# A change to a kernel

A Trainium2 kernel in raw Bass for eight cores. Each change is traced through the code before it is run; then its result is given, and at the end why.

## The inputs

From the reference program:

~~~python
kernel_name = 'mk_adaln_d1_jaxref_1024_23f766'
def setup_inputs(seed: int = 0):
    np.random.seed(seed)
    _w = jnp.asarray
    def _L0_attn_setup():
        import jax, jax.numpy as jnp
        import numpy as np
        DIM = 1024
        B, T = (4, 8192)
        key = jax.random.key(seed)
        ks = jax.random.split(key, 5)
        scale = 1.0 / np.sqrt(DIM)
        x = jax.random.normal(ks[0], (B, T, DIM), dtype=jnp.float32)
        w_in = jax.random.uniform(ks[1], (DIM, DIM), jnp.float32, -scale, scale)
        b_in = jax.random.uniform(ks[2], (DIM,), jnp.float32, -scale, scale)
        a = jnp.zeros((DIM,), jnp.float32)
        b = jnp.ones((DIM,), jnp.float32)
        w_out = jax.random.uniform(ks[3], (DIM, DIM), jnp.float32, -scale, scale)
        b_out = jax.random.uniform(ks[4], (DIM,), jnp.float32, -scale, scale)
        return {'x': x, 'w_in': w_in, 'b_in': b_in, 'a': a, 'b': b, 'w_out': w_out, 'b_out': b_out}
    _L0_attn_in = _L0_attn_setup()
    def _L0_ffn_setup():
        import jax, jax.numpy as jnp
        import numpy as np
        D_MODEL = 1024
        key = jax.random.key(seed)
        k_x, k_w, k_a1, k_a2 = jax.random.split(key, 4)
        x = jax.random.normal(k_x, (4, 2048, D_MODEL), dtype=jnp.float32)
        weight = jax.random.normal(k_w, (D_MODEL, D_MODEL), dtype=jnp.float32) * 0.02
        aux_weight1 = jax.random.normal(k_a1, (D_MODEL, D_MODEL), dtype=jnp.float32) * 0.02
        aux_weight2 = jax.random.normal(k_a2, (D_MODEL, D_MODEL), dtype=jnp.float32) * 0.02
        bias = jnp.zeros((D_MODEL,), dtype=jnp.float32)
        return {'x': x, 'weight': weight, 'aux_weight1': aux_weight1, 'aux_weight2': aux_weight2, 'bias': bias}
    _L0_ffn_in = _L0_ffn_setup()
    _L0_c = _w((lambda *s: np.random.randn(*s).astype(np.float32) * 0.05)(16, 1024))
    _L0_wmod = _w((lambda *s: np.random.randn(*s).astype(np.float32) * 0.05)(1024, 6 * 1024) * (1024 ** -0.5))
    _d = {
        "L0_attn_x": _L0_attn_in["x"],
        "L0_attn_w_in": _L0_attn_in["w_in"],
        "L0_attn_b_in": _L0_attn_in["b_in"],
        "L0_attn_a": _L0_attn_in["a"],
        "L0_attn_b": _L0_attn_in["b"],
        "L0_attn_w_out": _L0_attn_in["w_out"],
        "L0_attn_b_out": _L0_attn_in["b_out"],
        "L0_ffn_weight": _L0_ffn_in["weight"],
        "L0_ffn_aux_weight1": _L0_ffn_in["aux_weight1"],
        "L0_ffn_aux_weight2": _L0_ffn_in["aux_weight2"],
        "L0_ffn_bias": _L0_ffn_in["bias"],
        "L0_c": _L0_c,
        "L0_wmod": _L0_wmod,
    }
    _x0 = _d["L0_attn_x"]
    _d["L0_attn_x"] = jax.random.normal(jax.random.fold_in(jax.random.key(seed), 1), (16, 4096, 1024), dtype=_x0.dtype)
    del _x0
    return _d
~~~

## The kernel

This version passes the check below. Parts that the changes do not touch are left out, as marked.

~~~python
import contextlib
import numpy as np
import concourse.bass as bass
import concourse.mybir as mybir
from concourse.bass_utils import run_bass_kernel_spmd
F32 = mybir.dt.float32
BF16 = mybir.dt.bfloat16
AF = mybir.ActivationFunctionType
ALU = mybir.AluOpType
# ... lines 10 to 20 stand in the diff
O_SLOT = [0, 1, 2, 1, 0, 1, 2, 1]
W_AFTER = {3: 0, 4: 4, 5: 5, 6: 6, 7: 7, 8: 8, 9: 12}
O_AFTER = {3: 2, 4: 3, 5: 6, 6: 7, 7: 10}
W_QUAD = [0, 2, 3, 1, 0]
O_QUAD = [0, 2, 1, 3]
C_QUAD = [0, 2, 3, 1]
PREP_O = [0, 5, 6, 2, 1, 3, 4]
PREP_Q = [0, 3, 2, 3, 3, 0, 2]
# ... lines 29 to 38 stand in the diff
    return 2 * k + 3 if t == 3 and k + 2 < NCH else None
MOD_AFTER = {4: 0, 5: 1, 6: 2, 7: 3, 8: 4, 9: 5, 10: 6, 12: 7, 13: 8, 14: 9, 15: 10}
# ... lines 41 to 47 stand in the diff
    return 12 * n + 4 * i + m + 1
EV22, EV12, EV11 = 0, 1, 2
CP1, CP2, CP5 = 0, 1, 2
def build_program():
    nc = bass.Bass("TRN2", target_bir_lowering=False)
    x_h = nc.dram_tensor("x", [NCH, 4, 128, 4, 512], F32, kind="ExternalInput").ap()
    xt_h = nc.dram_tensor("xt", [NCH, 2, 128, 4, 1024], F32, kind="ExternalInput").ap()
# ... lines 55 to 63 left out
    out_h = nc.dram_tensor("out", [NCH, 4, 128, 4, 512], F32, kind="ExternalOutput").ap()
    ws_d = nc.dram_tensor("ws_d", [3, 7, 128, 2, 4, 512], BF16).ap()
    mr_d = nc.dram_tensor("mr_d", [2, 4, 512], F32).ap()
    with contextlib.ExitStack() as stp:
        def sb(name, shape, dt=F32):
            return stp.enter_context(nc.sbuf_tensor(name, shape, dt))
        def sem(name):
            return stp.enter_context(nc.semaphore(name))
        XA = sb("XA", [128, 4, 4, 512])
        YB = sb("YB", [128, 4, 4, 512])
        XC = sb("XC", [128, 4, 4, 512])
# ... lines 75 to 77 left out
        XR = sb("XR", [128, 4, 512])
        SQ = sb("SQ", [128, 2, 4, 512])
# ... lines 80 to 87 left out
        MOD = sb("MOD", [128, 48, 2])
# ... lines 89 to 95 left out
        Z = [stp.enter_context(nc.psum_tensor(f"z{i}", [128, 512], F32)) for i in range(4)]
        W = [stp.enter_context(nc.psum_tensor(f"w{i}", [128, 512], F32)) for i in range(4)]
        OST = [SS[:].rearrange("p a b c -> p (a b) c").bitcast(BF16),
               SQ[:, 0].bitcast(BF16)]
        WU = [XR[:, 0:2, :].rearrange("p a (b c) -> p (a b) c", c=128),
              XR[:, 2:4, :].rearrange("p a (b c) -> p (a b) c", c=128)]
# ... lines 102 to 128 left out
        s_ev = sem("s_ev")
        s_c21 = sem("s_c21")
        s_scan = sem("s_scan")
        s_tanh = sem("s_tanh")
        s_acc = [sem(f"s_acc{i}") for i in range(3)]
# ... lines 134 to 139 stand in the diff
        s_tk = sem("s_tk")
        s_sq = sem("s_sq")
        s_su = sem("s_su")
        s_stat = sem("s_stat")
        s_row = sem("s_row")
        s_b3 = sem("s_b3")
        s_b4 = sem("s_b4")
        s_vr = sem("s_vr")
        s_sd = sem("s_sd")
        s_rs = sem("s_rs")
# ... lines 150 to 164 stand in the diff
            return NCH - 1 if l == LN_LAST else (l - 2) // 2
        def xt_buf(K, h):
            return 1 if K < 2 else h
# ... lines 168 to 174 stand in the diff
                return 0 if k == 0 else 2 * k - 1
            return LN_LAST if k == NCH - 1 else 2 * k + 2
        def res_scale(n, i, m):
            t, k = SEQ[n]
# ... lines 179 to 182 left out
            if t == 2:
                return MOD[:, 16 + ct, b:b + 1], GAB[:, ct, b:b + 1]
            return 1.0, vecs[:, 4, ct:ct + 1]
        def md_bank(g):
            if g < 11:
                p = [q for q in MOD_AFTER if MOD_AFTER[q] == g][0]
                return Z[2:4] if p % 4 in (2, 3) else W[2:4]
            return Z[2:4] if g in MOD_GAP else W[2:4]
        def x2_ready(eng, k, i):
            if i == 3:
                eng.wait_ge(s_add, k + 1)
            else:
                eng.wait_ge(s_acc[i], 16 * (k + 1))
        def sync_program(sy):
            def raw_load(j):
                if j >= 3:
                    sy.wait_ge(s_wlo, j - 2)
                src = (a1_h if j < 5 else wt_h)[W_QUAD[j % 5]]
                sy.dma_start(out=SV[:, j % 3], in_=src).then_inc(s_rw[j % 3], 16)
            def prep_out(w, e):
                z = 7 * w + e
                sy.wait_ge(s_plo, z + 1)
                sy.dma_start(out=ws_d[w, PREP_O[e]].rearrange("p h k c -> p (h k c)"),
                             in_=OST[z % 2].rearrange("p a c -> p (a c)")
                             ).then_inc(s_po[z % 2], 16)
            def weight_load(q):
                if q >= 7 * NG:
                    return
                n, o = q // 7, q % 7
                g = SEQ[n][0] - 1
                if q < 3:
                    sy.wait_ge(s_mm, 4 * (13 + q) + 4)
                else:
                    sy.wait_ge(s_mm, mm_cnt((q - 3) // 7, (q - 3) % 7, 3))
                if o == 0 and SEQ[n][1] == 0:
                    zl = 7 * g + 6
# ... lines 219 to 224 stand in the diff
                else:
                    sy.wait_ge(s_add, k)
                sy.dma_start(out=XR[:], in_=x_h[k, RES_Q[3]]).then_inc(s_xr, 16)
            def xt_load(K, b, h):
                L = 4 * K + 2 * b + h
                if K < 2:
                    if L:
                        sy.wait_ge(s_tk, 4 * L)
                else:
                    sy.wait_ge(s_tk, 4 * (L - 1))
                    sy.wait_ge(s_su, 4 * (K - 1))
                    sy.wait_ge(s_po[1], 16 * 10)
                u = xt_buf(K, h)
                sy.dma_start(out=SQ[:, u].rearrange("p a c -> p (a c)"),
                             in_=xt_h[K, b, :, 2 * h:2 * h + 2].rearrange("p i c -> p (i c)")
                             ).then_inc(s_xt[u], 16)
# ... lines 241 to 247 stand in the diff
            raw_load(0)
            sy.dma_start(out=YB[:, 0], in_=a2_h[0]).then_inc(s_yq[0], 16)
            raw_load(1)
            sy.dma_start(out=YB[:, 2], in_=a2_h[2]).then_inc(s_yq[2], 16)
            raw_load(2)
            sy.dma_start(out=YB[:, 1], in_=a2_h[1]).then_inc(s_yq[1], 16)
            sy.dma_start(out=YB[:, 3], in_=a2_h[3]).then_inc(s_yq[3], 16)
            raw_load(3)
            for q in (0, 3, 2, 1):
                sy.dma_start(out=XA[:, q], in_=win_h[q]).then_inc(s_xq[q], 16)
            raw_load(4)
            xt_load(0, 0, 0)
            for i, q in ((0, 0), (1, 2), (2, 1)):
                sy.wait_ge(s_olo, i + 1)
                sy.dma_start(out=YB[:, q], in_=wout_h[q]).then_inc(s_yq[q], 16)
# ... lines 263 to 268 left out
            sy.wait_ge(s_olo, 4)
            sy.dma_start(out=YB[:, 3], in_=wout_h[3]).then_inc(s_yq[3], 16)
# ... lines 271 to 276 left out
            sy.wait_ge(s_plo, 7)
            for q in RES_Q:
                sy.dma_start(out=XA[:, q], in_=x_h[0, q]).then_inc(s_xq[q], 16)
# ... lines 280 to 287 left out
            for n, (t, k) in enumerate(SEQ):
                pt = SEQ[n - 1][0] if n else 0
                for o in range(7):
                    weight_load(7 * n + o + 3)
                    if n == 0 and o < 4:
                        prep_out(2, 2 * o)
# ... lines 294 to 302 stand in the diff
                        if o in (3, 4):
                            xt_load(k + 1, 0, o - 3)
                    if t == 3 and ln_ahead(n) is not None:
                        if o in (2, 3):
                            xt_load(k + 2, 1, o - 2)
                    if t == 1 and o == 5 and k + 1 < NCH:
                        sy.wait_ge(s_lo, 7 * n + 7)
                        for q in RES_Q:
                            sy.dma_start(out=XA[:, q], in_=x_h[k + 1, q]).then_inc(s_xq[q], 16)
                    if t == 2:
                        if o == 2:
# ... lines 314 to 326 stand in the diff
                    gp.wait_ge(s_md, u // 2)
                gp.dma_start(out=WU[u % 2], in_=wmod_h[u]).then_inc(s_mu[u % 2], 16)
            def spread(l):
                gp.wait_ge(s_rs, l + 1)
                if of_x(l):
                    gp.dma_start(out=mr_d[l % 2].rearrange("j (p i) -> p j i", i=4),
                                 in_=NT[:]).then_inc(s_b3, 16)
                else:
                    gp.dma_start(out=mr_d[l % 2].rearrange("j (g c) -> g j c", c=128),
                                 in_=SS[0:128:32, 0, 0, :].rearrange("p (j c) -> p j c", c=128)
                                 ).then_inc(s_b3, 16)
                gp.wait_ge(s_b3, 16 * (l + 1))
                if l == 0:
                    gp.wait_ge(s_po[0], 16 * 7)
                elif of_x(l):
                    gp.wait_ge(s_ap, 4 * l)
                gp.dma_start(out=SS[:].rearrange("p a b c -> p (a b) c"),
                             in_=mr_d[l % 2].partition_broadcast(128)).then_inc(s_b4, 16)
            def add_x(n, i):
                k = SEQ[n][1]
                if i == 2:
# ... lines 348 to 360 stand in the diff
            spread(0)
            for u in range(16, 48):
                mod_load(u)
            for n, (t, k) in enumerate(SEQ):
                if n == 1:
                    gp.wait_ge(s_po[0], 16 * 11)
                    spread(1)
                if ln_early(n) is not None and n > 1:
# ... lines 369 to 375 stand in the diff
                        add_out(n, 1)
                        spread(ln_ahead(n))
                        add_out(n, 2)
                        add_out(n, 3)
# ... lines 380 to 387 stand in the diff
                for kk in range(4):
                    te.matmul(ps[:], WR[:, wslot, 0, kk, c], OR[:, oslot, 0, kk, :],
                              start=(first and kk == 0), stop=False, skip_group_check=True)
                    te.matmul(ps[:], WR[:, wslot, 0, kk, c], OR[:, oslot, 1, kk, :],
                              start=False, stop=False, skip_group_check=True)
                for kk in range(4):
                    mm = te.matmul(ps[:], WR[:, wslot, 1, kk, c], OR[:, oslot, 0, kk, :],
# ... lines 395 to 415 left out
            def stats(l, ps):
                te.wait_ge(s_su, 4 * chunk_of(l) + 4)
                for j in range(4):
                    c = slice(128 * j, 128 * j + 128)
                    for g in range(4):
                        mm = te.matmul(ps[32 * g:32 * g + 32, c], ones[:],
                                       SS[:, j // 2, j % 2, 128 * g:128 * g + 128],
                                       start=True, stop=True)
                mm.then_inc(s_stat, 1)
# ... lines 425 to 427 left out
            for p in range(16):
                te.wait_ge(s_wlo, SW[p] + 1)
                te.wait_ge(s_olo, SO[p] + 1)
                bank = Z if p % 4 < 2 else W
# ... lines 432 to 444 left out
            for n, (t, k) in enumerate(SEQ):
                le = ln_early(n)
                for o in range(7):
# ... lines 448 to 450 left out
                    for m in range(4):
# ... lines 452 to 460 left out
                        elif o == 1:
                            te.wait_ge(s_cp, ev_cnt(n, CP1, m))
                        elif o == 2:
                            if n == 0:
                                te.wait_ge(s_gev, 28 + m + 1)
                            else:
                                te.wait_ge(s_ev, ev_cnt(n - 1, EV11, m))
                            if m == 2 and n < 2:
                                te.wait_ge(s_mde, (14, 24)[n])
                            if m == 3 and n < 2:
# ... lines 471 to 478 stand in the diff
                            te.wait_ge(s_cp, ev_cnt(n, CP5, m))
                        elif o == 5:
                            te.wait_ge(s_ev, ev_cnt(n, EV22, m))
                        else:
                            te.wait_ge(s_ev, ev_cnt(n, EV12, m))
                        block((W if o in (2, 4, 6) else Z)[m], q % 3, q % 3, m, o in (0, 2, 6))
# ... lines 485 to 488 left out
                        if n == 1 and (o, m) in MOD_G2:
                            te.wait_ge(s_ev, ev_cnt(0, EV11, 3))
# ... lines 491 to 493 left out
                        if o == 2 and m == 1 and le is not None and n > 1:
                            te.wait_ge(s_ev, ev_cnt(n - 1, EV11, 3))
                            stats(le, W[3])
                if n == 0:
# ... lines 498 to 506 stand in the diff
                inst.then_inc(s_dv, 1)
                own[0] += 1
# ... lines 509 to 514 left out
            def o_lo(i):
                src = (YB if i < 4 else XC)[:, O_QUAD[i % 4]]
# ... lines 517 to 519 left out
            def prep_lo(w, e):
                z = 7 * w + e
                R = (XA, YB, YB)[w]
                ve.wait_ge(s_phi, z + 1)
                if e == 1:
                    ve.scalar_tensor_tensor(prep_dst(z, 1),
                                            R[:, PREP_Q[e]], -1.0, prep_dst(z, 0),
                                            ALU.mult, ALU.subtract).then_inc(s_plo, 1)
# ... lines 528 to 530 left out
            def prep_s(w, i):
                R = (XA, YB, YB)[w]
                if i == 0:
# ... lines 534 to 537 left out
                    ve.tensor_tensor(R[:, 3], R[:, 1], R[:, 3], ALU.add).then_inc(s_pc, 1)
                elif i == 1:
                    ve.tensor_tensor(R[:, 3], R[:, 3], R[:, 0], ALU.subtract).then_inc(s_pc, 1)
                elif i == 2:
# ... lines 542 to 550 left out
            def traw(n, i):
                X = src_of(n)
                t, k = SEQ[n]
# ... lines 554 to 557 left out
                if i == 0:
                    if n:
                        ve.wait_ge(s_ev, ev_cnt(n - 1, EV22, 3))
                    ve.tensor_tensor(SV[:, 2], X[:, 1], X[:, 0], ALU.subtract).then_inc(s_t, 1)
                elif i == 1:
                    ve.wait_ge(s_lo, 7 * n + 1)
                    ve.wait_ge(s_t, 4 * n + 1)
                    ve.tensor_tensor(X[:, 0], X[:, 3], SV[:, 2], ALU.subtract).then_inc(s_t, 1)
                elif i == 2:
                    ve.tensor_tensor(X[:, 1], X[:, 3], X[:, 1], ALU.subtract).then_inc(s_t, 1)
                else:
                    ve.tensor_tensor(X[:, 0], X[:, 0], X[:, 2], ALU.subtract).then_inc(s_t, 1)
            def evict(n, e):
                t, k = SEQ[n]
                i = (0, 1, 3)[e]
                ps = (Z, W, W)[e]
# ... lines 574 to 589 stand in the diff
                k = SEQ[n][1]
                q = RES_Q[i]
                if i == 2:
                    ve.wait_ge(s_c21, 4 * n + 4)
                else:
                    ve.wait_ge(s_ev, ev_cnt(n, (EV22, EV12, None, EV11)[i], 3))
# ... lines 596 to 599 left out
                for m in range(4):
                    ct = 4 * (q // 2) + m
                    last = ve.tensor_tensor_scan(
                        YB[:, q, m], avs[:, ct:ct + 1].broadcast_to([128, 512]),
                        YB[:, q, m], CAR[:, q, m], ALU.mult, ALU.add)
                mark(last)
                settle()
                ve.tensor_copy(CAR[:, q], YB[:, q, :, 511:512]).then_inc(s_scan, 1)
            def add(n):
# ... lines 609 to 616 stand in the diff
                q = RES_Q[i]
                b = q % 2
                sq = SQ[:, i % 2]
                x2_ready(ve, j, i)
                if j or i:
                    ve.wait_ge(s_su, 4 * j + i)
                ve.tensor_tensor(TT[:], X[:, q, 0:2], X[:, q, 2:4], ALU.add)
                ve.wait_ge(s_sq, 4 * j + i + 1)
                mark(ve.tensor_tensor(sq[:, 0:2], sq[:, 0:2], sq[:, 2:4], ALU.add))
                settle()
                if i % 2 == 0:
                    ve.tensor_tensor(SS[:, 0, b], TT[:, 0], TT[:, 1], ALU.add)
                    ve.tensor_tensor(SS[:, 1, b], sq[:, 0], sq[:, 1], ALU.add).then_inc(s_su, 1)
                else:
                    ve.tensor_tensor(TT[:, 0], TT[:, 0], TT[:, 1], ALU.add)
                    mark(ve.tensor_tensor(sq[:, 0], sq[:, 0], sq[:, 1], ALU.add))
                    settle()
                    ve.tensor_tensor(SS[:, 0, b], SS[:, 0, b], TT[:, 0], ALU.add)
                    ve.tensor_tensor(SS[:, 1, b], SS[:, 1, b], sq[:, 0], ALU.add).then_inc(s_su, 1)
            def moments(l):
                if of_x(l):
                    return NT[:, 0:2], NT[:, 2:4], VR[:]
                return SS[:, 0, 0, 0:256], SS[:, 0, 0, 256:512], SS[:, 0, 1, 0:256]
            def variance(l):
                M, E, V = moments(l)
                if of_x(l):
                    ve.wait_ge(s_tk, 16 * chunk_of(l) + 16)
                else:
                    ve.wait_ge(s_row, chunk_of(l) + 1)
                mark(ve.tensor_tensor(V, M, M, ALU.mult))
                settle()
                ve.scalar_tensor_tensor(V, E, 1e-5, V, ALU.add, ALU.subtract).then_inc(s_vr, 1)
            def rstd(l):
                M, E, V = moments(l)
                ve.wait_ge(s_sd, l + 1)
                ve.reciprocal(E, V).then_inc(s_rs, 1)
            def apply(l, i):
                X = ln_src(l)
                q = APPLY_Q[i]
                b = q % 2
                if i == 0:
# ... lines 658 to 666 stand in the diff
                settle()
                ve.tensor_tensor(X[:, q], X[:, q],
                                 SS[:, 1, b].unsqueeze(1).broadcast_to([128, 4, 512]),
                                 ALU.mult).then_inc(s_ap, 1)
            def plus_one(v):
                ve.tensor_scalar_add(MOD[:, 8 * v:8 * v + 8, :], MOD[:, 8 * v:8 * v + 8, :],
                                     1.0).then_inc(s_modv, 1)
            def clamp(v):
                g = MOD[:, 8 * v:8 * v + 8, :]
                mark(ve.tensor_single_scalar(MSK[:], g, 0.0, ALU.is_ge))
                settle()
                mark(ve.tensor_scalar(SGN[:], MSK[:], 2.0, -1.0, ALU.mult, ALU.add))
                settle()
                mark(ve.tensor_tensor(MSK[:], g, SGN[:], ALU.mult))
# ... lines 681 to 683 left out
                ve.tensor_tensor(g, MSK[:], SGN[:], ALU.mult).then_inc(s_modv, 1)
# ... lines 685 to 692 left out
            ve.tensor_tensor(bb[:], vecs[:, 1], vecs[:, 2], ALU.mult)
# ... lines 694 to 726 left out
            variance(0)
            rstd(0)
            o_lo(7)
            w_lo(9)
            apply(0, 0)
            ve.wait_ge(s_mde, 8)
            plus_one(1)
            for i in range(1, 4):
                apply(0, i)
# ... lines 736 to 739 left out
            for n, (t, k) in enumerate(SEQ):
                pt = SEQ[n - 1][0] if n else 0
                late_in = n - 1 in LATE
                late = n in LATE
                nx = not late and n + 1 < NG
                le = ln_early(n)
                ll = LN_LAST if k == NCH - 1 else 2 * k + 2
                lp = ln_ahead(n - 1) if n else None
                la = ln_ahead(n)
                if n and not late_in:
                    evict(n - 1, EV11)
                if pt == 2 and not late_in:
                    add(n - 1)
                    lo(n, 2)
                    sums(le, 1)
                    traw(n, 2)
                    sums(le, 2)
                    sums(le, 3)
# ... lines 758 to 760 left out
                if n == 1:
                    variance(le)
                    rstd(le)
# ... lines 764 to 778 left out
                if lp is not None:
                    apply(lp, 0)
                lo(n, 4)
                if lp is not None:
                    apply(lp, 1)
                    apply(lp, 2)
                if le is not None and n > 1:
                    variance(le)
                    rstd(le)
# ... lines 788 to 794 left out
                if lp is not None:
                    apply(lp, 3)
                if n == 1:
                    apply(le, 0)
                    apply(le, 1)
                if n == 0:
                    prep_lo(2, 6)
                evict(n, EV22)
                lo(n, 6)
                if n == 1:
                    apply(le, 2)
                elif le is not None:
                    apply(le, 0)
                    apply(le, 1)
                evict(n, EV12)
                if nx:
                    if n == 1 or le is None:
                        traw(n + 1, 0)
                        lo(n + 1, 0)
                    else:
                        apply(le, 2)
                        lo(n + 1, 0)
                        traw(n + 1, 0)
# ... lines 818 to 823 stand in the diff
                    ve.wait_ge(s_modv, 2)
                    ve.tensor_tensor(GAB[:], MOD[:, 16:24, :],
                                     vecs[:, 3].unsqueeze(2).broadcast_to([128, 8, 2]),
                                     ALU.mult).then_inc(s_modv, 1)
# ... lines 828 to 833 left out
                if t == 2:
                    sums(ll, 0)
# ... lines 836 to 842 stand in the diff
                    scan(n, 3)
                if n == 1:
# ... lines 845 to 866 stand in the diff
                if i in W_AFTER:
                    sc.wait_ge(s_mm, 4 * W_AFTER[i] + 4)
                sc.activation(WR[:, W_SLOT[i], 0], SV[:, i % 3], AF.Identity).then_inc(s_whi, 1)
            def o_hi(i):
# ... lines 871 to 876 left out
                src = (YB if i < 4 else XC)[:, O_QUAD[i % 4]]
                sc.activation(OR[:, O_SLOT[i], 0], src, AF.Identity).then_inc(s_ohi, 1)
            def g_evict(g, i):
                p = 8 * g + 2 * i + 1
                dst = (XC, YB)[g]
                if g == 1 and i == 0:
                    sc.wait_ge(s_plo, 14)
                bank = Z if i % 2 == 0 else W
                for m in range(4):
                    sc.wait_ge(s_mm, 4 * p + m + 1)
                    sc.activation(dst[:, C_QUAD[i], m], bank[m][:],
                                  AF.Identity).then_inc(s_gev, 1)
            def md_evict(g):
                pc, pr = md_bank(min(g, 23))
                if g >= 1:
                    sc.wait_ge(s_mds, g)
                    sc.activation(MOD[:, 2 * g - 2:2 * g, :],
                                  pc[:, 0:4].rearrange("p (a b) -> p a b", b=2),
                                  AF.Identity).then_inc(s_mde, 1)
                if g < 24:
                    sc.wait_ge(s_md, g + 1)
                    sc.activation(MRW[:], pr[:, 0:256].rearrange("p (a b) -> p a b", b=128),
                                  AF.Identity).then_inc(s_mdr, 1)
            def prep_hi(w, e):
                z = 7 * w + e
                R = (XA, YB, YB)[w]
# ... lines 903 to 914 left out
                sc.activation(prep_dst(z, 0), R[:, q], AF.Identity,
                              scale=(-1.0 if e == 1 else 1.0)).then_inc(s_phi, 1)
            def hi(n, o):
                q = 7 * n + o
                t, k = SEQ[n]
# ... lines 920 to 930 left out
                sc.activation(OR[:, q % 3, 0], t_src(n, o), AF.Identity).then_inc(s_hi, 1)
            def copies(n, c, m0=0, m1=4):
                i = (3, 1, 0)[c]
                bank = (Z, Z, W)[c]
                for m in range(m0, m1):
                    sc.wait_ge(s_mm, mm_cnt(n, c, m))
                    if c == CP1 and n:
                        sc.wait_ge(s_ev, ev_cnt(n - 1, EV11, m))
                    scale, bias = res_scale(n, i, m)
                    sc.activation(SV[:, c, m], bank[m][:], AF.Identity, scale=scale,
                                  bias=bias).then_inc(s_cp, 1)
            def c21(n):
# ... lines 943 to 964 stand in the diff
                if k == 0 and i == 0:
                    sc.wait_ge(s_modv, 5)
                if i == 2:
# ... lines 968 to 977 stand in the diff
                u = xt_buf(K, h)
                L = 4 * K + 2 * b + h
# ... lines 980 to 983 left out
                v = SQ[:, u].rearrange("p (i a) c -> p i (a c)", i=2)
                for i in range(2):
                    sc.activation(v[:, i], v[:, i], AF.Identity, scale=1.0 / D,
                                  accum_out=NT[:, b, 2 * h + i:2 * h + i + 1]).then_inc(s_tk, 1)
                for i in range(2):
                    sc.wait_ge(s_tk, 4 * L + i + 1)
                    sc.activation(v[:, i], v[:, i], AF.Square, scale=32.0,
                                  accum_out=NT[:, 2 + b, 2 * h + i:2 * h + i + 1]
                                  ).then_inc(s_tk, 1)
            def square(l, i):
                j = chunk_of(l)
                q = RES_Q[i]
                if j == 0 and i < 2:
                    sc.wait_ge(s_po[1], 16 * 10)
# ... lines 998 to 1004 stand in the diff
            def sqrt(l):
                sc.wait_ge(s_vr, l + 1)
                V = VR[:] if of_x(l) else SS[:, 0, 1, 0:256]
                sc.activation(V, V, AF.Sqrt).then_inc(s_sd, 1)
            def affine(l, i):
                X = ln_src(l)
                q = APPLY_Q[i]
                if i == 0 and l == 0:
                    sc.wait_ge(s_modv, 1)
                if i == 0 and l == 2:
                    sc.wait_ge(s_modv, 5)
                sc.wait_ge(s_ap, 4 * l + i + 1)
                v = aff_idx(l)
                for m in range(4):
                    ct = 4 * (q // 2) + m
                    b = q % 2
                    sc.activation(X[:, q, m], X[:, q, m], AF.Identity,
                                  scale=MOD[:, v + 8 + ct, b:b + 1],
                                  bias=MOD[:, v + ct, b:b + 1]).then_inc(s_af, 1)
# ... lines 1024 to 1071 left out
            sqrt(0)
# ... lines 1073 to 1079 left out
            affine(0, 0)
            affine(0, 1)
            md_evict(9)
            affine(0, 2)
            affine(0, 3)
# ... lines 1085 to 1088 left out
            for n, (t, k) in enumerate(SEQ):
                pt = SEQ[n - 1][0] if n else 0
                late_in = n - 1 in LATE
                late = n in LATE
                nx = not late and n + 1 < NG
                le = ln_early(n)
                ll = LN_LAST if k == NCH - 1 else 2 * k + 2
# ... lines 1096 to 1102 left out
                copies(n, CP1, 0, 2)
# ... lines 1104 to 1108 left out
                if pt == 2 and not late_in:
                    square(le, 1)
                if pt == 3:
                    tanh(n - 1, EV11)
                copies(n, CP1, 2, 4)
                if pt == 2 and not late_in:
                    square(le, 2)
                if pt == 3:
                    scale(n - 1, 2)
                if n == 0:
                    md_evict(12)
                if n == 1:
                    md_evict(23)
                    sqrt(1)
                if n == 0:
                    hi(n, 3)
                    prep_hi(2, 2)
                    copies(n, CP2, 0, 2)
                    md_evict(13)
                    prep_hi(2, 3)
                    copies(n, CP2, 2, 4)
                    md_evict(14)
                elif n == 1:
                    copies(n, CP2, 0, 2)
                    md_evict(24)
# ... lines 1134 to 1141 stand in the diff
                    if la is not None:
                        tokens(k + 2, 0, 0)
                    copies(n, CP2)
                    if pt == 3:
                        scale(n - 1, 3)
# ... lines 1147 to 1150 left out
                if lp is not None:
                    copies(n, CP5, 0, 1)
                    affine(lp, 0)
                    copies(n, CP5, 1, 4)
                    affine(lp, 1)
                elif n > 1 and le is not None:
                    copies(n, CP5, 0, 1)
                    row(le, W[3])
                    sqrt(le)
                    copies(n, CP5, 1, 4)
                else:
                    if la is not None:
                        tokens(k + 2, 0, 1)
                    copies(n, CP5)
# ... lines 1165 to 1167 left out
                if lp is not None:
                    affine(lp, 2)
                    affine(lp, 3)
                if n == 1:
                    affine(le, 0)
                if n == 0:
                    tokens(1, 0, 0)
                if la is not None:
                    tokens(k + 2, 1, 0)
                hi(n, 6)
                if n == 1:
                    affine(le, 1)
                elif le is not None:
                    affine(le, 0)
                if t == 3:
                    tanh(n, EV22)
                if n == 0:
                    tokens(1, 0, 1)
                if la is not None:
# ... lines 1187 to 1189 left out
                if n == 1:
                    affine(le, 2)
                elif le is not None:
                    affine(le, 1)
                    affine(le, 2)
                if t == 3:
                    scale(n, 0)
                    tanh(n, EV12)
# ... lines 1198 to 1200 left out
                if n == 1:
                    affine(le, 3)
                elif le is not None:
                    affine(le, 3)
                if n == 0:
                    tokens(1, 1, 0)
                if la is not None:
                    sqrt(la)
                if t == 3:
                    scale(n, 1)
                if t == 2:
                    square(ll, 0)
                if n == 0:
# ... lines 1214 to 1233 stand in the diff
        F3 = {}
        for n_, (t_, k_) in enumerate(SEQ):
            if t_ == 3:
                F3[n_] = len(F3)
        with nc.Block() as blk:
            @blk.sync
            def _(sy):
                sync_program(sy)
            @blk.gpsimd
            def _(gp):
                pool_program(gp)
# ... lines 1245 to 1257 left out
def kernel(**inputs):
# ... lines 1259 to 1276 left out
    for core in range(8):
        xt = x[2 * core:2 * core + 2].reshape(2, NCH, 128, 4, D)
        xc = x[2 * core:2 * core + 2].reshape(2, NCH, 512, 2, 4, 128)
        ct = cmat[2 * core:2 * core + 2].reshape(2, 8, 128)
        in_maps.append(dict(
            common,
            x=np.ascontiguousarray(xc.transpose(1, 3, 0, 5, 4, 2).reshape(NCH, 4, 128, 4, 512)),
# ... lines 1284 to 1287 left out
    out = np.stack([np.asarray(r["out"]).reshape(NCH, 2, 2, 128, 4, 512) for r in res.results])
    out = out.transpose(0, 3, 1, 6, 2, 5, 4)
    return np.ascontiguousarray(out.reshape(16, 4096, D)).astype(np.float32)
~~~

## The check

Each version is built for the chip and then run in the instruction-level simulator with its race detector on. The run must end, and the outputs must be finite and agree with the reference within bounds. A version can fail by a data race, a semaphore race, a deadlock, NaN or inf, wrong values, a read of memory that it has not written, or a refusal by the build. The simulator fills memory that was never written with NaN and refuses most reads of bytes that still belong to an earlier tile.

## Change 1, to the kernel above

~~~diff
--- before.py
+++ after.py
@@ -10,11 +10,11 @@
 D = 1024
 NCH = 8
 SEQ = [(1, 0), (2, 0)]
-for _k in range(1, NCH):
+for _k in range(1, NCH - 1):
     SEQ += [(1, _k), (3, _k - 1), (2, _k)]
-SEQ += [(3, NCH - 1)]
+SEQ += [(1, NCH - 1), (2, NCH - 1), (3, NCH - 2), (3, NCH - 1)]
 NG = len(SEQ)
-LATE = (0, NG - 2)
+LATE = (0, NG - 4)
 SW = [0, 1, 2, 3, 3, 2, 1, 4, 5, 6, 7, 8, 8, 7, 6, 9]
 SO = [0, 1, 1, 0, 2, 3, 3, 2, 4, 5, 5, 4, 6, 7, 7, 6]
 W_SLOT = [0, 1, 2, 0, 0, 2, 1, 0, 2, 2]
@@ -29,10 +29,11 @@
 RES_Q = [3, 1, 2, 0]
 APPLY_Q = [0, 1, 3, 2]
 G3_PLACE = [1, 3, 0, 2]
+LN_LAST = 2 * NCH - 1
 def ln_early(n):
-    t, k = SEQ[n]
-    if t == 1 and k >= 1:
-        return 2 * k
+    if n > 1 and SEQ[n - 1][0] == 2:
+        k = SEQ[n - 1][1]
+        return LN_LAST if k == NCH - 1 else 2 * k + 2
     return 1 if n == 1 else None
 def ln_ahead(n):
     t, k = SEQ[n]
@@ -41,7 +42,6 @@
 MOD_G1 = {(0, 1): 11, (0, 3): 12, (1, 1): 13, (1, 3): 14}
 MOD_GAP = range(15, 22)
 MOD_G2 = {(0, 1): 22, (0, 3): 23}
-LN_LAST = 2 * NCH - 1
 def mm_cnt(n, o, m):
     return 64 + 4 * (7 * n + o) + m + 1
 def ev_cnt(n, i, m):
@@ -134,6 +134,8 @@
         s_add = sem("s_add")
         s_xr = sem("s_xr")
         s_scl = sem("s_scl")
+        s_fin = sem("s_fin")
+        s_end = sem("s_end")
         s_oac = [sem(f"s_oac{i}") for i in range(4)]
         s_sto = [sem(f"s_sto{i}") for i in range(4)]
         s_xt = [sem("s_xt0"), sem("s_xt1")]
@@ -150,15 +152,18 @@
         s_ap = sem("s_ap")
         s_dv = sem("s_dv")
         s_af = sem("s_af")
+        def x2_of(k):
+            return XA if k == NCH - 1 else XC
         def src_of(n):
-            return {1: XA, 2: YB, 3: XC}[SEQ[n][0]]
+            t, k = SEQ[n]
+            return x2_of(k) if t == 3 else (XA, YB)[t - 1]
         def t_src(n, o):
             X = src_of(n)
             return [X[:, 0], X[:, 0], SV[:, 2], X[:, 1], X[:, 3], X[:, 0], X[:, 2]][o]
         def ln_src(l):
-            return XA if (l == 0 or (l % 2 == 1 and l != LN_LAST)) else XC
+            return XA if of_x(l) else x2_of(chunk_of(l))
         def of_x(l):
-            return ln_src(l) is XA
+            return l == 0 or (l % 2 == 1 and l != LN_LAST)
         def chunk_of(l):
             if of_x(l):
                 return (l + 1) // 2
@@ -168,7 +173,7 @@
         def xt_cnt(K, b, h):
             return 2 * b + h + 1 + 4 * K if K < 2 else 2 * (K - 2) + b + 1 + (8 if h else 0)
         def aff_idx(l):
-            return 0 if ln_src(l) is XA else 24
+            return 0 if of_x(l) else 24
         def src_ln(n):
             t, k = SEQ[n]
             if t == 1:
@@ -219,6 +224,14 @@
                     sy.wait_ge(s_po[0], 16 * (zl // 2 + 1))
                     sy.wait_ge(s_po[1], 16 * ((zl + 1) // 2))
                 sy.dma_start(out=WR[:, q % 3], in_=ws_d[g, o]).then_inc(s_wl[q % 3], 16)
+            def xr_last():
+                sy.wait_ge(s_add, NCH)
+                sy.wait_ge(s_sto[RES_Q[3]], 16 * NCH)
+                sy.dma_start(out=XR[:], in_=out_h[NCH - 1, RES_Q[3]]).then_inc(s_xr, 16)
+            def store_last(m):
+                sy.wait_ge(s_fin, m + 1)
+                sy.dma_start(out=out_h[NCH - 1, RES_Q[3], :, m], in_=XA[:, G3_PLACE[3], m]
+                             ).then_inc(s_end, 16)
             def xr_load(k):
                 if k == 0:
                     sy.wait_ge(s_md, 24)
@@ -241,7 +254,7 @@
             def store(k, i):
                 x2_ready(sy, k, i)
                 q = RES_Q[i]
-                sy.dma_start(out=out_h[k, q], in_=XC[:, q]).then_inc(s_sto[q], 16)
+                sy.dma_start(out=out_h[k, q], in_=x2_of(k)[:, q]).then_inc(s_sto[q], 16)
             sy.dma_start(out=vecs[:], in_=vec_h).then_inc(s_vec, 16)
             sy.dma_start(out=silc[:], in_=c_h).then_inc(s_vec, 16)
             sy.dma_start(out=sel[:], in_=sel_h).then_inc(s_vec, 16)
@@ -294,9 +307,10 @@
                         if o < 3:
                             prep_out(2, 2 * o + 1)
                     if o == 0 and pt == 2 and n - 1 not in LATE:
-                        store(k - 1, 1)
-                        store(k - 1, 3)
-                        store(k - 1, 2)
+                        kp = SEQ[n - 1][1]
+                        store(kp, 1)
+                        store(kp, 3)
+                        store(kp, 2)
                     if n == 0 and o in (0, 2, 4, 6):
                         xt_load(1, o // 4, o % 4 // 2)
                     if t == 1 and k >= 1 and k + 1 < NCH:
@@ -314,13 +328,14 @@
                             xr_load(k)
                         if o == 6:
                             store(k, 0)
-                if t == 2 and n in LATE:
-                    store(k, 1)
-                    store(k, 2)
-                    store(k, 3)
+                    if n == NG - 1 and o == 3:
+                        xr_last()
+            for m in range(4):
+                store_last(m)
             for q in range(4):
                 sy.wait_ge(s_sto[q], 16 * NCH)
-                sy.wait_ge(s_oac[q], 16 * NCH)
+                sy.wait_ge(s_oac[q], 16 * (NCH - (1 if q == G3_PLACE[3] else 0)))
+            sy.wait_ge(s_end, 64)
         def pool_program(gp):
             def mod_load(u):
                 if u >= 2:
@@ -348,13 +363,13 @@
                     gp.wait_ge(s_c21, 4 * n + 4)
                 else:
                     gp.wait_ge(s_ev, ev_cnt(n, (EV22, EV12)[i], 3))
-                gp.dma_start(out=XC[:, RES_Q[i]], in_=x_h[k, RES_Q[i]],
+                gp.dma_start(out=x2_of(k)[:, RES_Q[i]], in_=x_h[k, RES_Q[i]],
                              accum_op=ALU.add).then_inc(s_acc[i], 16)
             def add_out(n, i):
                 k = SEQ[n][1]
                 gp.wait_ge(s_scl, 4 * k + i + 1)
                 gp.wait_ge(s_sto[RES_Q[i]], 16 * (k + 1))
-                gp.dma_start(out=out_h[k, RES_Q[i]], in_=XC[:, G3_PLACE[i]],
+                gp.dma_start(out=out_h[k, RES_Q[i]], in_=src_of(n)[:, G3_PLACE[i]],
                              accum_op=ALU.add).then_inc(s_oac[G3_PLACE[i]], 16)
             for u in range(16):
                 mod_load(u)
@@ -369,7 +384,7 @@
                     spread(ln_early(n))
                 if t == 3:
                     if ln_ahead(n) is None:
-                        for i in range(4):
+                        for i in range(3 if n == NG - 1 else 4):
                             add_out(n, i)
                     else:
                         add_out(n, 0)
@@ -380,8 +395,6 @@
                 if t == 2:
                     for i in range(3):
                         add_x(n, i)
-                    if k == NCH - 1:
-                        spread(LN_LAST)
         def tensor_program(te):
             def block(ps, wslot, oslot, m, first):
                 c = slice(m * 128, m * 128 + 128)
@@ -471,8 +484,6 @@
                                 te.wait_ge(s_mdr, (15, 24)[n])
                             if m == 3 and le is not None and n > 1:
                                 te.wait_ge(s_row, chunk_of(le) + 1)
-                            if m == 3 and n == NG - 1:
-                                te.wait_ge(s_row, NCH)
                         elif o == 3:
                             te.wait_ge(s_cp, ev_cnt(n, CP2, m))
                         elif o == 4:
@@ -498,9 +509,6 @@
                     te.wait_ge(s_c21, 4)
                     for g in MOD_GAP:
                         mod_step(g)
-                if t == 2 and n in LATE:
-                    te.wait_ge(s_ev, ev_cnt(n, EV11, 3))
-                    stats(LN_LAST, W[3])
         def vector_program(ve):
             own = [0]
             def mark(inst):
@@ -574,16 +582,16 @@
                 sv = SV[:, (2, 1, 0)[e]]
                 o = (3, 4, 6)[e]
                 q = RES_Q[i]
-                if t == 2 and k >= 1:
+                if t == 2 and 1 <= k < NCH - 1:
                     ve.wait_ge(s_oac[q], 16 * k)
                 for m in range(4):
                     ve.wait_ge(s_mm, mm_cnt(n, o, m))
                     ve.wait_ge(s_cp, ev_cnt(n, (CP5, CP2, CP1)[e], m))
                     if t == 3:
-                        ve.tensor_tensor(XC[:, G3_PLACE[i], m], ps[m][:], sv[:, m],
+                        ve.tensor_tensor(src_of(n)[:, G3_PLACE[i], m], ps[m][:], sv[:, m],
                                          ALU.add).then_inc(s_ev, 1)
                     else:
-                        dst = YB if t == 1 else XC
+                        dst = YB if t == 1 else x2_of(k)
                         ve.scalar_tensor_tensor(dst[:, q, m], ps[m][:], res_scale(n, i, m)[0],
                                                 sv[:, m], ALU.mult, ALU.add).then_inc(s_ev, 1)
             def scan(n, i):
@@ -609,8 +617,16 @@
                 k = SEQ[n][1]
                 ve.wait_ge(s_xr, 16 * (k + 1))
                 ve.wait_ge(s_ev, ev_cnt(n, EV11, 3))
-                ve.tensor_tensor(XC[:, RES_Q[3]], XC[:, RES_Q[3]], XR[:],
+                X = x2_of(k)
+                ve.tensor_tensor(X[:, RES_Q[3]], X[:, RES_Q[3]], XR[:],
                                  ALU.add).then_inc(s_add, 1)
+            def fin_last():
+                ve.wait_ge(s_xr, 16 * (NCH + 1))
+                pl = G3_PLACE[3]
+                for m in range(4):
+                    ve.wait_ge(s_tanh, 3 * NCH - 1 + m + 1)
+                    ve.scalar_tensor_tensor(XA[:, pl, m], XA[:, pl, m], MOD[:, 40 + m, 0:1],
+                                            XR[:, m], ALU.mult, ALU.add).then_inc(s_fin, 1)
             def sums(l, i):
                 X = ln_src(l)
                 j = chunk_of(l)
@@ -658,9 +674,8 @@
                     ve.wait_ge(s_b4, 16 * (l + 1))
                 if of_x(l):
                     ve.wait_ge(s_xq[q], 16 * (chunk_of(l) + 2))
-                if X is XC:
-                    k = NCH - 1 if l == LN_LAST else (l - 2) // 2
-                    ve.wait_ge(s_sto[q], 16 * (k + 1))
+                if not of_x(l):
+                    ve.wait_ge(s_sto[q], 16 * (chunk_of(l) + 1))
                 mark(ve.tensor_tensor(X[:, q], X[:, q],
                                       SS[:, 0, b].unsqueeze(1).broadcast_to([128, 4, 512]),
                                       ALU.subtract))
@@ -818,6 +833,9 @@
                         apply(le, 3)
                 if n == 1:
                     apply(le, 3)
+                elif late and le is not None:
+                    apply(le, 2)
+                    apply(le, 3)
                 if n == 0:
                     ve.wait_ge(s_mde, 12)
                     clamp(2)
@@ -836,7 +854,7 @@
                 if la is not None:
                     variance(la)
                     rstd(la)
-                if n == 0:
+                if late:
                     scan(n, 1)
                     scan(n, 2)
                     evict(n, EV11)
@@ -845,22 +863,13 @@
                     ve.wait_ge(s_mde, 24)
                     plus_one(4)
                     clamp(5)
-                if late and t == 2:
-                    evict(n, EV11)
-                    add(n)
-                    sums(LN_LAST, 1)
-                    sums(LN_LAST, 2)
-                    sums(LN_LAST, 3)
-                    variance(LN_LAST)
-                    rstd(LN_LAST)
-                    for i in range(4):
-                        apply(LN_LAST, i)
                 if late:
                     lo(n + 1, 0)
                     traw(n + 1, 0)
                     traw(n + 1, 1)
                     lo(n + 1, 1)
             evict(NG - 1, EV11)
+            fin_last()
         def scalar_program(sc):
             def w_hi(i):
                 sc.wait_ge(s_rw[i % 3], 16 * (i // 3 + 1))
@@ -943,22 +952,28 @@
                 t, k = SEQ[n]
                 if n == 0:
                     sc.wait_ge(s_plo, 21)
-                if t == 2 and k >= 1:
+                if t == 2 and 1 <= k < NCH - 1:
                     sc.wait_ge(s_oac[2], 16 * k)
                 for m in range(4):
                     sc.wait_ge(s_mm, mm_cnt(n, 5, m))
                     scale, bias = res_scale(n, 2, m)
                     if t == 3:
-                        a = sc.activation(XC[:, G3_PLACE[2], m], Z[m][:], AF.Tanh,
+                        a = sc.activation(src_of(n)[:, G3_PLACE[2], m], Z[m][:], AF.Tanh,
                                           scale=1.0, bias=bias)
                     else:
-                        a = sc.activation((YB if t == 1 else XC)[:, 2, m], Z[m][:], AF.Identity,
+                        a = sc.activation((YB if t == 1 else x2_of(k))[:, 2, m], Z[m][:], AF.Identity,
                                           scale=scale, bias=bias)
                     a.then_inc(s_c21, 1)
             def tanh(n, e):
                 pl = G3_PLACE[(0, 1, 3)[e]]
                 sc.wait_ge(s_ev, ev_cnt(n, e, 3))
-                sc.activation(XC[:, pl], XC[:, pl], AF.Tanh).then_inc(s_tanh, 1)
+                X = src_of(n)
+                sc.activation(X[:, pl], X[:, pl], AF.Tanh).then_inc(s_tanh, 1)
+            def tanh_last():
+                pl = G3_PLACE[3]
+                for m in range(4):
+                    sc.wait_ge(s_ev, ev_cnt(NG - 1, EV11, m))
+                    sc.activation(XA[:, pl, m], XA[:, pl, m], AF.Tanh).then_inc(s_tanh, 1)
             def scale(n, i):
                 k = SEQ[n][1]
                 pl = G3_PLACE[i]
@@ -968,10 +983,11 @@
                     sc.wait_ge(s_c21, 4 * n + 4)
                 else:
                     sc.wait_ge(s_tanh, 3 * k + (1, 2, None, 3)[i])
+                X = src_of(n)
                 for m in range(4):
                     ct = [4 + m, m, 4 + m, m][i]
                     b = [1, 1, 0, 0][i]
-                    f = sc.activation(XC[:, pl, m], XC[:, pl, m], AF.Identity,
+                    f = sc.activation(X[:, pl, m], X[:, pl, m], AF.Identity,
                                       scale=MOD[:, 40 + ct, b:b + 1])
                 f.then_inc(s_scl, 1)
             def tokens(K, b, h):
@@ -998,7 +1014,7 @@
                 x2_ready(sc, j, i)
                 if 4 * j + i >= 2:
                     sc.wait_ge(s_su, 4 * j + i - 1)
-                sc.activation(SQ[:, i % 2], XC[:, q], AF.Square).then_inc(s_sq, 1)
+                sc.activation(SQ[:, i % 2], x2_of(j)[:, q], AF.Square).then_inc(s_sq, 1)
             def row(l, ps):
                 sc.wait_ge(s_stat, chunk_of(l) + 1)
                 sc.activation(SS[:, 0, 0, :], ps[:], AF.Identity).then_inc(s_row, 1)
@@ -1134,8 +1150,9 @@
                     copies(n, CP2, 2, 4)
                     hi(n, 3)
                 elif le is not None:
-                    copies(n, CP2)
+                    copies(n, CP2, 0, 1)
                     square(le, 3)
+                    copies(n, CP2, 1, 4)
                     hi(n, 3)
                 else:
                     hi(n, 3)
@@ -1214,20 +1231,11 @@
                     for g in MOD_GAP:
                         md_evict(g)
                     tokens(1, 1, 1)
-                if late and t == 2:
-                    square(LN_LAST, 1)
-                    square(LN_LAST, 2)
-                    square(LN_LAST, 3)
-                    row(LN_LAST, W[3])
-                    sqrt(LN_LAST)
-                    for i in range(4):
-                        affine(LN_LAST, i)
                 if late:
                     hi(n + 1, 0)
                     hi(n + 1, 1)
-            tanh(NG - 1, EV11)
             scale(NG - 1, 2)
-            scale(NG - 1, 3)
+            tanh_last()
         def prep_dst(z, h):
             v = OST[z % 2].rearrange("p a c -> p (a c)")
             return v[:, 2048 * h:2048 * h + 2048].rearrange("p (k c) -> p k c", c=512)
~~~

### Trace

1. The diff, in order:
- `SEQ`: the tail becomes n=20 (1,7), 21 (2,7), 22 (3,6), 23 (3,7). NG stays 2+18+4=24, and `LATE`=(0,20).
- `ln_early` keys on a preceding t=2 step; `LN_LAST`=15 moves up.
- New semaphores `s_fin` and `s_end`; `x2_of(7)`=XA; `src_of`, `ln_src`, `of_x` and `aff_idx` follow it.
- Sync: `xr_last`, `store_last`, stores through `x2_of`, `kp`, and the final waits.
- Pool: `add_x` and `add_out` operands, three `add_out` at n=23, the special spread removed.
- TensorE: the `s_row` wait at n=23 and the late `stats` removed.
- VectorE: `evict`, `add`, `fin_last`, `apply` waits, late applies and scans, late LN removed.
- ScalarE: `c21`, `tanh`, `tanh_last`, `scale`, `square` operands; `square(le, 3)` moved; late LN removed.

2. LN numbering. `ln_early`: n=2→2, n=5→4, n=20→14 (SEQ[19]=(2,6)), n=22→15. `ln_ahead`: n=3→3, n=18→13, n=22 (k=6)→None. The order 13 (applied at 19), 14 (at 20), 15 (at 22) is monotone, so `s_rs`, `s_b4`, `s_ap` and `s_vr` keep their l+1 counts. `of_x(15)` is False and `chunk_of(15)`=7. `ln_early` is called only after `LN_LAST` is bound.

3. Is XA free when n=21 writes chunk 7's x2? The readers of XA were n=20's hi, lo and traw. `evict(21, EV22)` waits for `mm_cnt(21, 3, m)`, after every matmul of n=20; PE matmuls complete in program order, and those matmuls needed n=20's operands. No x load follows, since `k + 1 < NCH` fails at k=7. `c21(21)` waits on o=5 likewise.

4. Was the `s_oac` wait needed at k=7? It protected XC places still being read by `add_out`. At k=7 the destination is XA, which no `add_out` has read by then. For k=6, `1 <= k < NCH - 1` keeps 16*6, met by n=18. The dropped wait loses nothing.

5. n=20, now late. VectorE has le=14: `apply(le,0)` and `(le,1)`, then after EV12 the `nx` branch is skipped and the new `elif late and le is not None` supplies 2 and 3. Scalar affines 0..3 of l=14 therefore all get their `s_ap`. Then scans 1 and 2, `evict(EV11)`, scan 3, and operands for n=21. `traw(21,1)` waits `s_lo` 7*21+1, supplied by the preceding `lo(n + 1, 0)`. Whether n=21's omitted lines skip work already done hangs on unseen lines; `late_in` exists, and n=1 has the same (1)→(2) succession. Likewise scan 0 is in unprinted lines.

6. n=21 has le, lp and la all None. `sums(15,0)` waits `s_acc[0]`≥128, from `add_x(21,0)`, and `s_su`≥28. It overwrites SS, whose last readers, `apply(14,*)`, ran earlier on VectorE. `square(ll, 0)` writes `SQ[:, 0]`; the last tokens finished around n=18. XC then feeds n=22 through `traw(22,0)`, and `src_ln(22)`=14.

7. n=22 is the first t=3 step with an early LN. Does the stats chain cycle? PE after o=2, m=1 runs `stats(15, W[3])`, needing `s_su`≥32. That needs `square(le, 3)`, now behind `copies(n, CP2, 0, 1)`, which needs only o=1, m=0, already issued. `row` follows `copies(n, CP5, 0, 1)`, needing o=2, m=0. PE holds o=2, m=3 until `s_row`≥8. No cycle; the removed n=23 `s_row` wait is replaced by this generic one.

8. Pool at n=22: `spread(15)` comes before `add_out(22,*)`. It waits `s_rs`≥16, from `rstd(le)` after `lo(n, 4)`, which depends on nothing Pool has pending. `add_out(22,3)` waits `s_scl`≥28, produced by `scale(22,3)` in n=23's `else` branch with pt=3. No printed line waits on these late adds before the final `s_oac`.

9. ScalarE and VectorE later in n=22: `affine(le, 0)`, `tanh(n, EV22)`, affines 1 and 2, `scale`, `tanh(n, EV12)`. VectorE issues `evict(EV22)`, applies 0 and 1, `evict(EV12)`, apply 2, then n=23's operands and apply 3. VectorE does not wait on these tanhs. The placement of `hi(23,0)` is unprinted; (1,k)→(3,k-1) uses the same interleaving before `affine(le, 3)`.

10. Stores at n=22, o=0: `kp`=7, so `store(7,1)`, `(7,3)`, `(7,2)` from XA. The waits are `s_acc[1]`, `s_add`≥8, `s_acc[2]`. `evict(21, EV11)` and then `add(21)` open n=22 on VectorE. `apply(15,i)` waits `s_sto[q]`≥128 before overwriting XA, so raw x2 is saved first. Each `s_sto` reaches 8 stores.

11. Could `xr_last` overwrite XR too early or read stale DRAM? It waits `s_add`≥8 (VectorE's last XR read) and `s_sto[0]`≥128, all eight stores to quadrant 0 landed; the Trainium skill's DMA page says the full count is what means data landed. `add_out(23)` touches only RES_Q 3, 1, 2, so quadrant 0 of the last chunk is not accumulated into. It sits at n=23, o=3, after the last weight load, q=167.

12. `s_tanh` arithmetic: seven earlier t=3 steps give 21, n=23's EV22 and EV12 give 23=3*NCH-1. `tanh_last` m brings 24..27; `fin_last` waits 24+m. `tanh(22,EV11)` precedes n=23's tanhs in ScalarE order. `tanh_last` waits each `ev_cnt(23, EV11, m)`.

13. `fin_last` operands: XA and XR are fp32 SBUF at partition 0, scalar `MOD[:,40+m,0:1]`. `scale` i=3 used ct=m, b=0: the same gate. Result tanh*gate + stored x2 equals the old accumulate. MOD's clamp was ordered long before through ScalarE's `s_modv` wait. `s_xr`: eight loads plus one gives 144=16*9.

14. `store_last(m)` waits `s_fin` m+1, hence after XR was read from `out_h`; no WAR on DRAM. Place 2 of XA is written by evict only after o=6's operands were taken. Final counts: `s_oac[2]` gets 7 (i=3 skipped once), and `q == G3_PLACE[3]` is 2, so 112; the others 128; `s_end` 4*16=64. At the tail `scale(23,2)` brings `s_scl` to 31, what `add_out(23,2)` needs.

15. Weighing: every printed wait closes. The riskiest new access is XA taking chunk 7's x2 and the read-back of `out_h` into XR; the first closes at `ve.wait_ge(s_mm, mm_cnt(n, o, m))`, the second at `sy.wait_ge(s_sto[RES_Q[3]], 16 * NCH)`. The remaining doubt is the unprinted branches for pt=1 with `late_in` at n=21. A pass is forecast.

Verdict before the run: it passes the check (chance of passing: 85 in 100).

### Result

The version passed the check. It also gave the right result on a Trainium2 chip.

## Why change 1 passed

A near version failed with a semaphore race:

~~~text
SemaphoreRace: SP (I-701) increments semaphore 152:s_oac2 from 112 to 128 and is not ordered after Pool (I-16783)'s wait for it >= 112, which can be met by Pool (I-1016) (incremented it to 112) and also by this update: on hardware the wait may pass after either.
~~~

From that version to this one:

~~~diff
--- before.py
+++ after.py
@@ -136,4 +136,5 @@
         s_scl = sem("s_scl")
         s_fin = sem("s_fin")
+        s_end = sem("s_end")
         s_oac = [sem(f"s_oac{i}") for i in range(4)]
         s_sto = [sem(f"s_sto{i}") for i in range(4)]
@@ -231,5 +232,5 @@
                 sy.wait_ge(s_fin, m + 1)
                 sy.dma_start(out=out_h[NCH - 1, RES_Q[3], :, m], in_=XA[:, G3_PLACE[3], m]
-                             ).then_inc(s_oac[G3_PLACE[3]], 16)
+                             ).then_inc(s_end, 16)
             def xr_load(k):
                 if k == 0:
@@ -334,5 +335,6 @@
             for q in range(4):
                 sy.wait_ge(s_sto[q], 16 * NCH)
-                sy.wait_ge(s_oac[q], 16 * (NCH + (3 if q == G3_PLACE[3] else 0)))
+                sy.wait_ge(s_oac[q], 16 * (NCH - (1 if q == G3_PLACE[3] else 0)))
+            sy.wait_ge(s_end, 64)
         def pool_program(gp):
             def mod_load(u):
~~~

The place nearest to breaking is the end of the last chunk, where `store_last` runs on SP while Pool's accumulating DMAs may still be in flight.

In the near version `store_last` signalled `s_oac[G3_PLACE[3]]`, that is `s_oac[2]`. Pool's seven `add_out(n, 3)` (chunks 0 to 6) bring it to 7*16 = 112, and the four stores would carry it to 176 = `16 * (NCH + 3)`. `store_last` waits only on `s_fin`, which follows VectorE and ScalarE work; nothing printed makes it follow the completion of `add_out(22, 3)`. So a 16 from SP could stand in for a missing 16 from Pool. The message says this: SP (I-701) moves `s_oac2` from 112 to 128 without being ordered after Pool (I-16783)'s wait for 112. I-701 is the `store_last` DMA that lands first: no other printed line of SP increments `s_oac[2]`, and I-701 finds the count at 112. Pool's wait for 112 is in no printed line; only the message reports it.

Here `.then_inc(s_end, 16)` leaves `s_oac[2]` to Pool alone, so 112 has one meaning: all seven adds landed. SP then waits 112 there and 64 on `s_end`, which is 4*16. The message reports a breach of this rule: an increment that could also meet a wait must be ordered after that wait, or after the increments that the wait counts.

The trace in hindsight. Step 14 decided it: `s_oac[2]` gets 7 increments, 112, and `s_end` 4*16=64, both recounted. It counted them without asking which engines share a semaphore, which is what the near version got wrong. Steps 11 to 13 also hold: `s_xr` reaches 144, `s_tanh` 24 to 27. Steps 5 and 9 rested on left-out lines (what n=21 skips, scan 0, the placement of `hi(23,0)`); the pass settles these doubts for the simulator, and the chip run gave the right result.

To carry over. When a change lets a second engine's DMA signal completion, check whether its semaphore already has a wait for the first engine's total that the new increments could meet while they are ordered neither after that wait nor after the increments it counts.
